# A change to a kernel

A Trainium2 kernel in raw Bass. Each change is traced through the code before it is run; then its result is given, and at the end why.

## The inputs

From the reference program:

~~~python
kernel_name = 'mk_gnn_resnorm_d1_gnn_r64_8cc6f9'
~~~

The reference program's inputs, by name, type and shape:

~~~text
x: float32 [100000, 128]
src: int32 [50000]
dst: int32 [50000]
edge_attr_20: float32 [50000, 20]
edge_weight: float32 [50000]
L0_gnn_W_in2f: float32 [128, 128]
L0_gnn_W_f1: float32 [20, 128]
L0_gnn_b_f1: float32 [128]
L0_gnn_W_f2: float32 [128, 128]
L0_gnn_b_f2: float32 [128]
L0_gnn_W_o1: float32 [128, 128]
L0_gnn_b_o1: float32 [128]
L0_gnn_W_o2: float32 [128, 128]
L0_gnn_b_o2: float32 [128]
~~~

## The kernel

This version passes the check below. Parts that the changes do not touch are left out, as marked.

~~~python
import concourse.bass as bass
from concourse import mybir
from contextlib import ExitStack
def gnn_resnorm_kernel(nc, x, dstT, src, srcT, attrT, weightT, W_in2f, W_f1, b_f1, W_f2, b_f2,
                       W_o1, b_o1, W_o2, b_o2, out):
    f32, bf16, i32 = mybir.dt.float32, mybir.dt.bfloat16, mybir.dt.int32
    ALU = mybir.AluOpType
    ACT = mybir.ActivationFunctionType
    N, F = x.shape
    R, E = attrT.shape
    TE, NTILES = dstT.shape
    T = 4
    GE = T * TE
    NG = E // GE
    U = 4
    V = 6
    VS = 3
    NI = NG // U
    LEAD = 9
    NM = NI - LEAD
    assert NI * U == NG and NG * GE == E and NTILES * TE == E and F == 128
    MIX = ((0, (0, 1)), (1, (2,)), (2, (3, 4)), (3, (5,)))
    RING = (LEAD + 1) * U
    assert V % VS == 0 and V % 2 == 0 and 0 <= NG - NM * V <= U
    DUMP = GE
    CN = 12
    Q = CN // 4
    NCH = N // (128 * CN)
    NPP = NCH * CN
    ND = 128 * NPP
    TP, TN = 80, 2
    assert ND + TP * TN == N
    NS = 4
    KN = NCH // NS
    assert Q * NS % 6 == 0
    assert NCH == KN * NS + 1
    LOG2 = 0.6931471805599453
    EPS = 1e-5
# ... lines 39 to 44 left out
    def chunked(a):
        return a[0:ND, :].rearrange("(p c) f -> p (c f)", c=NPP)
    def rest(a):
        return a[ND:N, :].rearrange("(p c) f -> p (c f)", c=TN)
    x_ch, agg_ch, out_ch = chunked(x), chunked(agg_dram), chunked(out)
    def wait(engine, semaphore, count):
        if not isinstance(count, int) or count > 0:
# ... lines 52 to 57 stand in the diff
            return ctx.enter_context(nc.sbuf_tensor(name, shape, dt))
        def sem(name):
            return ctx.enter_context(nc.semaphore(name))
        w_in = sb("w_in", [F, F])
        w_f1 = sb("w_f1", [R, F])
        w_f2 = sb("w_f2", [F, F])
        w_o1 = sb("w_o1", [F, F])
# ... lines 65 to 74 stand in the diff
        ident = sb("ident", [128, 128])
        zeros = sb("zeros", [128, ZN * F])
        weight = sb("weight", [TE, NTILES])
        src_col = sb("src_col", [TE, NTILES], i32)
        src_f = sb("src_f", [TE, NTILES])
        dump_i = sb("dump_i", [TE, T], i32)
        dump = sb("dump", [TE, T])
        not_after = sb("not_after", [TE, GE])
        dst_idx = [sb(f"dst_idx{j}", [TE, T], i32) for j in range(U)]
        attr = [sb(f"attr{j}", [R, GE]) for j in range(U)]
        xg = [sb(f"xg{j}", [TE, T, F]) for j in range(U)]
# ... lines 86 to 92 stand in the diff
        same = [sb(f"same{k}", [TE, SAME_AT[T]]) for k in range(2)]
        rank = [sb(f"rank{k}", [TE, T]) for k in range(2)]
        dumped = sb("dumped", [TE, T])
        agg_idx = [sb(f"agg_idx{v}", [TE, T], i32) for v in range(VS)]
        sums = [sb(f"sums{v}", [TE, T, F]) for v in range(VS)]
# ... lines 98 to 104 stand in the diff
        dmean = sb("dmean", [128, CN])
        msum = [sb(f"msum{k}", [128, CN]) for k in range(2)]
        m2 = sb("m2", [128, CN])
        var = [sb(f"var{k}", [128, CN]) for k in range(2)]
# ... lines 109 to 119 stand in the diff
        dst_in = [sem(f"dst_in{j}") for j in range(U)]
        src_in = [sem(f"src_in{v}") for v in range(VS)]
        attr_in = [sem(f"attr_in{j}") for j in range(U)]
        xg_in = [sem(f"xg_in{j}") for j in range(U)]
        zeroed = sem("zeroed")
        added = sem("added")
        xn_in = [sem(f"xn_in{s}") for s in range(NS)]
        an_in = [sem(f"an_in{s}") for s in range(NS)]
        out_done = [sem(f"out_done{s}") for s in range(NS)]
        zeros_set = sem("zeros_set")
        pool_consts = sem("pool_consts")
        dve_consts = sem("dve_consts")
        left_ready = sem("left_ready")
        split_step = sem("split_step")
# ... lines 134 to 136 left out
        z1_ready = sem("z1_ready")
        abs1_ready = sem("abs1_ready")
        e1_ready = sem("e1_ready")
        l1_ready = sem("l1_ready")
        s1_ready = sem("s1_ready")
        xtp_ready = sem("xtp_ready")
        xt_ready = sem("xt_ready")
# ... lines 144 to 157 stand in the diff
        l2_ready = sem("l2_ready")
        s2_ready = sem("s2_ready")
        y_ready = sem("y_ready")
        xy_ready = sem("xy_ready")
# ... lines 162 to 174 stand in the diff
        N_WEIGHTS = 9
        def batch(k, s, q, back):
            n = Q * s + q - back
            turns = n // (Q * NS)
            n -= turns * Q * NS
            return NS * (k + turns) + n // Q, n // Q, n % Q, Q * NS * (k + turns) + n
        def b_slot(s, q):
            return (Q * s + q) % 2
        def z_slot(s, q):
            return (Q * s + q) % 3
        def real(*at_batch):
            return not isinstance(at_batch[3], int) or at_batch[3] >= 0
        def node_loop(engine, step):
            for s in range(NS):
                for q in range(Q):
                    step(0, s, q)
            with engine.Fori(1, KN) as k:
                for s in range(NS):
                    for q in range(Q):
                        step(k, s, q)
            for q in range(Q):
                step(KN, 0, q)
        LAST = (KN, 0, Q - 1)
        REST = Q * NCH
        RS, RB = 1, REST % 2
        block = ctx.enter_context(nc.Block())
        @block.sync
        def _(sp):
            for j in range(U):
                sp.dma_start(dst_idx[j][:, :], dstT[:, j * T:(j + 1) * T]).then_inc(dst_in[j], 16)
                sp.dma_start(attr[j][:, :], attrT[:, j * GE:(j + 1) * GE]).then_inc(attr_in[j], 16)
            for t, a in ((w_f1, W_f1), (w_in, W_in2f), (w_f2, W_f2), (w_o1, W_o1), (w_o2, W_o2)):
# ... lines 207 to 222 stand in the diff
                sp.wait_ge(z1_ready, U * i + j + 1)
                sp.dma_start(attr[j][:, :], attrT[:, bass.ds((i + 1) * U * GE + j * GE, GE)]).then_inc(attr_in[j], 16)
            def next_back(s, b):
                m = V * s + b
                sp.wait_ge(same_ready, m + 1)
                sp.dma_start(src_row[b % VS][:, :],
                             src[bass.ds((m + VS) * GE, GE)].partition_broadcast(128)).then_inc(src_in[b % VS], 16)
            zero_ch = agg_dram[0:NZ * 128 * ZN, :].rearrange("(p c) f -> p (c f)", p=128)
            sp.wait_ge(zeros_set, 1)
            sp.dma_start(agg_dram[NZ * 128 * ZN:N + DUMP, :].rearrange("(p c) f -> p (c f)", c=ZN),
                         zeros[0:ZREST // ZN, :]).then_inc(zeroed, 16)
            def zero(n):
                sp.dma_start(zero_ch[:, bass.ds(n * ZN * F, ZN * F)], zeros[:, :]).then_inc(zeroed, 16)
            for n in range(NZ % LEAD):
                zero(n)
            with sp.Fori(0, LEAD) as i:
                for j in range(U):
                    for n in range(j * (NZ // LEAD) // U, (j + 1) * (NZ // LEAD) // U):
                        zero(i * (NZ // LEAD) + NZ % LEAD + n)
                    next_front(i, j)
            with sp.Fori(0, NM - 1) as s:
                for j, backs in MIX:
                    next_front(LEAD + s, j)
# ... lines 246 to 249 left out
            def load_x(c, s):
                sp.dma_start(xn[s][:, :, :].rearrange("p c f -> p (c f)"),
                             x_ch[:, bass.ds(c * CN * F, CN * F)]).then_inc(xn_in[s], 16)
            def load_agg(c, s):
                sp.dma_start(an[s][:, :, :].rearrange("p c f -> p (c f)"),
                             agg_ch[:, bass.ds(c * CN * F, CN * F)]).then_inc(an_in[s], 16)
            def store(c, s):
                sp.dma_start(out_ch[:, bass.ds(c * CN * F, CN * F)],
                             rows_out[s][:, :, :].rearrange("p c f -> p (c f)")).then_inc(out_done[s], 16)
            def step(c, s):
                if not isinstance(c, int) or c >= 2:
                    sp.wait_ge(rows_ready, c - 1)
# ... lines 262 to 268 stand in the diff
                load_x(s, s)
            sp.wait_ge(added, 16 * NTILES)
            for s in range(NS):
                load_agg(s, s)
            for s in range(NS):
                step(s, s)
            with sp.Fori(1, KN - 1) as k:
                for s in range(NS):
                    step(NS * k + s, s)
            for s in range(NS):
                step(NS * (KN - 1) + s, s)
                if s == RS:
                    sp.dma_start(an[RS][0:TP, 0:TN, :].rearrange("p c f -> p (c f)"), rest(agg_dram)).then_inc(an_in[RS], 16)
            step(NCH - 1, 0)
            sp.dma_start(xn[RS][0:TP, 0:TN, :].rearrange("p c f -> p (c f)"), rest(x)).then_inc(xn_in[RS], 16)
            sp.wait_ge(rows_ready, NCH - 1)
            store(NCH - 2, (NCH - 2) % NS)
            sp.wait_ge(rows_ready, NCH)
            store(NCH - 1, 0)
            sp.wait_ge(rows_ready, NCH + 1)
            sp.dma_start(rest(out), rows_out[RS][0:TP, 0:TN, :].rearrange("p c f -> p (c f)")).then_inc(out_done[RS], 16)
            for s in range(NS):
                sp.wait_ge(out_done[s], 16 * (KN + (s in (0, RS))))
        @block.gpsimd
        def _(pool):
            def gather(i, j, tiles):
                for t in tiles:
                    pool.indirect_dma_start(
                        out=xg[j][:, t, :], out_offset=None, in_=x,
                        in_offset=bass.IndirectOffsetOnAxis(ap=dst_idx[j][:, t:t + 1], axis=0),
                    ).then_inc(xg_in[j], 16)
            def ready_to_gather(i, j):
                pool.wait_ge(dst_in[j], 16 * (i + 1))
                wait(pool, xtp_ready, U * (i - 1) + j + 1)
                pool.sem_inc(gather_turns, 1)
            def add(s, b):
# ... lines 305 to 307 left out
                wait(pool, added, 16 * T * m)
                pool.sem_inc(add_turns, 1)
                for t in range(T):
                    pool.indirect_dma_start(
                        out=agg_dram, in_=sums[b % VS][:, t, :], in_offset=None,
                        out_offset=bass.IndirectOffsetOnAxis(ap=agg_idx[b % VS][:, t:t + 1], axis=0),
                        compute_op=ALU.add,
# ... lines 315 to 322 left out
            pool.affine_select(out=not_after[:, :], in_=not_after[:, :], compare_op=ALU.is_ge, fill=0.0,
                               base=GE - TE, pattern=[[-1, GE]], channel_multiplier=1).then_inc(pool_consts, 1)
            pool.iota(dump_i[:, :], pattern=[[TE, T]], base=N, channel_multiplier=1).then_inc(pool_consts, 1)
# ... lines 326 to 328 left out
            with pool.Fori(1, LEAD + 1) as i:
# ... lines 330 to 333 left out
            pool.sem_inc(add_turns, 1)
            def add_and_gather(s):
                for b in range(V):
                    add(s, b)
                    for g in range(b * U * T // V, (b + 1) * U * T // V):
                        if g % T == 0:
                            ready_to_gather(LEAD + s + 1, g // T)
                        gather(LEAD + s + 1, g // T, (g % T,))
            add_and_gather(0)
            with pool.Fori(1, NM - 1) as s:
                add_and_gather(s)
# ... lines 345 to 356 stand in the diff
            with pool.Fori(1, KN) as k:
                for s in range(NS):
                    normalise(NS * k + s, s, k)
            normalise(NCH - 1, 0, KN)
            normalise(NCH, RS, KN, TP, TN)
        @block.tensor
# ... lines 363 to 372 stand in the diff
                wait(pe, s1_ready, n)
                nc.tensor.matmul(z1_ps[:, 0:GE], w_f1[:, :], attr[j][:, :], start=True, stop=True).then_inc(z1_ready, 1)
                pe.wait_ge(xg_in[j], 16 * T * (i + 1))
                wait(pe, xt_ready, n)
                for t in range(T):
                    last = nc.tensor.transpose(xt_ps[:, t * TE:(t + 1) * TE], xg[j][:, t, :], ident[0:TE, 0:TE])
                last.then_inc(xtp_ready, 1)
            def message(i, j):
# ... lines 381 to 398 stand in the diff
                wait(pe, sums_ready, m)
                for t in range(T):
                    for u in range(t, T):
                        last = nc.tensor.matmul(
                            sum_ps[0:TE, t * F:(t + 1) * F],
# ... lines 404 to 448 stand in the diff
                                            start=False, stop=(t == tiles - 1), skip_group_check=True)
# ... lines 450 to 464 stand in the diff
        @block.scalar
        def _(act):
            act.preload_act_table_set("natural_log_exp_and_others")
            act.wait_ge(weights_in, 16 * N_WEIGHTS)
            def abs1(i, j):
                n = U * i + j
                act.wait_ge(z1_ready, n + 1)
                wait(act, s1_ready, n)
                nc.scalar.activation(e1[:, :], z1_ps[:, 0:GE], ACT.Abs, bias=bf1_col[:, :]).then_inc(abs1_ready, 1)
            def exp1(i, j):
                act.wait_ge(abs1_ready, U * i + j + 1)
                nc.scalar.activation(e1[:, :], e1[:, :], ACT.Exp, scale=-1.0).then_inc(e1_ready, 1)
            def copy_xt(i, j):
                n = U * i + j
                act.wait_ge(xtp_ready, n + 1)
                wait(act, hp_ready, n - 1)
                nc.scalar.activation(xt[j % 2][:, :], xt_ps[:, 0:GE], ACT.Copy).then_inc(xt_ready, 1)
# ... lines 482 to 490 stand in the diff
            def copy_sums(s, b):
                m = V * s + b
                act.wait_ge(sump_ready, m + 1)
                wait(act, added, 16 * T * (m - VS + 1))
                nc.scalar.activation(sums[b % VS][:, :, :].rearrange("p t f -> p (t f)"), sum_ps[0:TE, :],
                                     ACT.Copy).then_inc(sums_ready, 1)
            def front(i, j):
                abs1(*after(i, j))
                exp1(*after(i, j))
                copy_xt(*after(i, j))
                ln1(*after(i, j))
                copy_h(i, j)
            def both(s, last=False):
                for j, backs in MIX:
                    if last and j == U - 1:
                        copy_h(LEAD + s, j)
                    else:
                        front(LEAD + s, j)
# ... lines 509 to 514 left out
            for j in range(U):
                front(0, j)
            with act.Fori(1, LEAD) as i:
                for j in range(U):
                    front(i, j)
            both(0)
            with act.Fori(1, NM - 1) as s:
                both(s)
# ... lines 523 to 533 stand in the diff
                wait(act, s2_ready, b - 2)
                nc.scalar.activation(e2[z][:, 0:W], z2_ps[z][:, 0:W], ACT.Abs, bias=bo1_col[:, :]).then_inc(abs2_ready, 1)
            def exp2(c, s, q, b, W=512):
                z = z_slot(s, q)
                act.wait_ge(abs2_ready, b + 1)
                nc.scalar.activation(e2[z][:, 0:W], e2[z][:, 0:W], ACT.Exp, scale=-1.0).then_inc(e2_ready, 1)
            def ln2(c, s, q, b, W=512):
                z = z_slot(s, q)
                act.wait_ge(e2_ready, b + 1)
                nc.scalar.activation(e2[z][:, 0:W], e2[z][:, 0:W], ACT.Ln, bias=1.0).then_inc(l2_ready, 1)
# ... lines 544 to 568 stand in the diff
            rough_rstd(NCH, RS, TP, TN)
        @block.vector
        def _(dve):
            nc.vector.memset(zeros[:, :], 0.0).then_inc(zeros_set, 1)
            nc.vector.memset(ones3[:, :], 1.0)
            dve.wait_ge(weights_in, 16 * N_WEIGHTS)
            nc.vector.tensor_scalar(neg_bf1[:, :], bf1_col[:, :], -1.0, None, ALU.mult)
            nc.vector.tensor_scalar(neg_bo1[:, :], bo1_col[:, :], -1.0, None, ALU.mult)
# ... lines 577 to 597 stand in the diff
                wait(dve, w_ready, n - 1)
# ... lines 599 to 611 stand in the diff
                dve.wait_ge(src_in[b % VS], 16 * (V // VS * s + b // VS + 1))
                wait(dve, sump_ready, m - 1)
                for u in range(T):
                    last = nc.vector.scalar_tensor_tensor(
                        same[b % 2][:, SAME_AT[u]:SAME_AT[u + 1]], src_row[b % VS][0:TE, 0:TE * (u + 1)],
                        src_f[:, bass.ds(T * m + u, 1)], not_after[:, GE - TE * (u + 1):GE],
                        ALU.is_equal, ALU.mult, accum_out=rank[b % 2][:, u:u + 1])
                last.then_inc(same_ready, 1)
            def index(s, b):
                m = V * s + b
                dve.wait_ge(same_ready, m + 1)
                nc.vector.scalar_tensor_tensor(dumped[:, :], rank[b % 2][:, :], 1.5, dump[:, :],
                                               ALU.is_gt, ALU.mult).then_inc(dumped_ready, 1)
                dve.wait_ge(dumped_ready, m + 1)
# ... lines 626 to 647 stand in the diff
            both(0)
# ... lines 649 to 654 stand in the diff
            def softplus2(c, s, q, b, W=512):
                p, z = b_slot(s, q), z_slot(s, q)
                dve.wait_ge(l2_ready, b + 1)
                wait(dve, y_ready, b - 1)
                nc.vector.scalar_tensor_tensor(s2[p][:, 0:W], z2_ps[z][:, 0:W], neg_bo1[:, :], e2[z][:, 0:W],
                                               ALU.max, ALU.add).then_inc(s2_ready, 1)
            def residual(c, s, q, b, loads, P=128, tiles=4):
                rows = xn[s][0:P, 4 * q:4 * q + tiles, :]
                if q == 0:
                    dve.wait_ge(xn_in[s], 16 * loads)
                dve.wait_ge(y_ready, b + 1)
                nc.vector.tensor_tensor(rows, y_ps[b_slot(s, q)][0:P, 0:tiles * F].rearrange("p (t f) -> p t f", t=tiles),
                                        rows, ALU.add).then_inc(xy_ready, 1)
            def statistics(c, s, q, b, P=128, tiles=4):
                dve.wait_ge(xy_ready, b + 1)
                for r in range(4 * q, 4 * q + tiles):
                    last = nc.vector.bn_stats(stats[0:P, r, :], xn[s][0:P, r, :])
                last.then_inc(stats_ready, 1)
# ... lines 673 to 753 stand in the diff
    import numpy as _np
    import concourse.bacc as _bacc
    from concourse import mybir as _mybir
    from concourse.bass_utils import run_bass_kernel_spmd as _run
    TILE = 125
    def tiled(a):
        return _np.ascontiguousarray(_np.asarray(a).reshape(-1, TILE).T)
    arrays = {
# ... lines 762 to 764 left out
        "b_f2": L0_gnn_b_f2, "W_o1": L0_gnn_W_o1, "b_o1": L0_gnn_b_o1, "W_o2": L0_gnn_W_o2, "b_o2": L0_gnn_b_o2,
# ... lines 766 to 774 left out
~~~

## The check

Each version is built for the chip and then run in the instruction-level simulator with its race detector on. The run must end, and the outputs must be finite and agree with the reference within bounds. A version can fail by a data race, a semaphore race, a deadlock, NaN or inf, wrong values, a read of memory that it has not written, or a refusal by the build. The simulator fills memory that was never written with NaN and refuses most reads of bytes that still belong to an earlier tile. The race detector takes semaphore waits and drains, with what follows from them, as order. Queue order serves between TensorE's matmuls and transposes, except in the row-tile case below; on another engine it does not order a compute instruction's write after an earlier compute instruction's read, whatever the distance. It also counts as data races, when nothing orders them, two engines on one PSUM bank and 32-partition quadrant, reads included; two matmuls from different row tiles of one tiling mode into one bank and quadrant; and two Pool instructions in which different Q7 cores both read or both write the same 16 partitions, the cores being counted from each operand's start partition. A wait on an engine's compute instruction covers its earlier compute instructions. Most reads of SBUF or PSUM bytes last written under another tensor's name are refused, padding included.

## Change 1, to the kernel above

~~~diff
--- before.py
+++ after.py
@@ -52,6 +52,8 @@
             engine.wait_ge(semaphore, count)
     def after(i, j):
         return (i, j + 1) if j + 1 < U else (i + 1, 0)
+    def before(i, j):
+        return (i, j - 1) if j > 0 else (i - 1, U - 1)
     ctx = ExitStack()
     with ctx:
         def sb(name, shape, dt=f32):
@@ -65,10 +67,12 @@
         w_o2 = sb("w_o2", [F, F])
         bf1_col = sb("bf1_col", [F, 1])
         bo1_col = sb("bo1_col", [F, 1])
-        b_rows = sb("b_rows", [1, 2, F])
-        c_rows = sb("c_rows", [1, 2, F])
-        c_parts = sb("c_parts", [1, 2, 3, F], bf16)
-        c3 = sb("c3", [3, 2, T, F], bf16)
+        bf2_col = sb("bf2_col", [F, 1])
+        bo2_row = sb("bo2_row", [1, F])
+        cf_col = sb("cf_col", [F, 1])
+        c_row = sb("c_row", [1, F])
+        c_parts = sb("c_parts", [1, 3, F], bf16)
+        c3 = sb("c3", [3, T, F], bf16)
         ones3 = sb("ones3", [3, 128], bf16)
         neg_bf1, neg_bo1 = sb("neg_bf1", [F, 1]), sb("neg_bo1", [F, 1])
         left_f1, left_o1 = sb("left_f1", [F, 1]), sb("left_o1", [F, 1])
@@ -86,7 +90,8 @@
         e1 = sb("e1", [F, GE])
         s1 = [sb(f"s1_{k}", [F, GE]) for k in range(2)]
         xt = [sb(f"xt{k}", [F, GE]) for k in range(2)]
-        h = sb("h", [TE, T, F])
+        h = sb("h", [F, GE])
+        mt = [sb(f"mt{k}", [F, GE]) for k in range(2)]
         msg = sb("msg", [128, RING * T * F])
         src_row = [sb(f"src_row{v}", [128, GE], i32) for v in range(VS)]
         SAME_AT = [TE * t * (t + 1) // 2 for t in range(T + 1)]
@@ -98,7 +103,6 @@
         xn = [sb(f"xn{s}", [128, CN, F]) for s in range(NS)]
         an, rows_out = ([msg[:, n * CN * F:(n + 1) * CN * F].rearrange("p (c f) -> p c f", c=CN)
                          for n in range(a, a + NS)] for a in (0, NS))
-        at = [sb(f"at{k}", [F, 512]) for k in range(2)]
         s2 = [sb(f"s2_{k}", [F, 512]) for k in range(2)]
         e2 = [sb(f"e2_{k}", [F, 512]) for k in range(3)]
         stats = sb("stats", [128, CN, 6])
@@ -109,11 +113,11 @@
         rstd0 = [sb(f"rstd0_{k}", [128, CN]) for k in range(2)]
         newton = sb("newton", [128, CN])
         rstd = [sb(f"rstd{k}", [128, CN]) for k in range(2)]
-        nmr = [sb(f"nmr{k}", [128, CN]) for k in range(2)]
+        nmean = [sb(f"nmean{k}", [128, CN]) for k in range(2)]
         bank = [ctx.enter_context(nc.psum_tensor(f"bank{n}", [128, 512], f32)) for n in range(8)]
-        z1_ps, xt_ps, h_ps, w_ps, sum_ps = bank[0:5]
+        z1_ps, xt_ps, h_ps, w_ps, m_ps, sum_ps = bank[0:6]
         c_ps = bank[7]
-        at_ps, z2_ps, y_ps = bank[0:2], bank[2:5], bank[5:7]
+        z2_ps, y_ps = bank[0:3], bank[3:5]
         weights_in = sem("weights_in")
         edges_in = sem("edges_in")
         c3_in = sem("c3_in")
@@ -144,14 +148,14 @@
         hp_ready = sem("hp_ready")
         h_ready = sem("h_ready")
         w_ready = sem("w_ready")
+        mt_ready = sem("mt_ready")
+        mp_ready = sem("mp_ready")
         msg_ready = sem("msg_ready")
         same_ready = sem("same_ready")
         dumped_ready = sem("dumped_ready")
         agg_idx_ready = sem("agg_idx_ready")
         sump_ready = sem("sump_ready")
         sums_ready = sem("sums_ready")
-        atp_ready = sem("atp_ready")
-        at_ready = sem("at_ready")
         z2_ready = sem("z2_ready")
         abs2_ready = sem("abs2_ready")
         e2_ready = sem("e2_ready")
@@ -162,13 +166,13 @@
         stats_ready = sem("stats_ready")
         moments_ready = sem("moments_ready")
         square_ready = sem("square_ready")
-        m2_ready = sem("m2_ready")
+        newton_turns = sem("newton_turns")
         newton_1_ready = sem("newton_1_ready")
         newton_2_ready = sem("newton_2_ready")
         var_ready = sem("var_ready")
         lnvar_ready = sem("lnvar_ready")
         rough_ready = sem("rough_ready")
-        rstd_ready = sem("rstd_ready")
+        newton_3_ready = sem("newton_3_ready")
         norm_ready = sem("norm_ready")
         rows_ready = sem("rows_ready")
         normalise_turns = sem("normalise_turns")
@@ -207,16 +211,15 @@
                 sp.dma_start(t[:, :], a).then_inc(weights_in, 16)
             sp.dma_start(bf1_col[:, :], b_f1.rearrange("(p a) -> p a", a=1)).then_inc(weights_in, 16)
             sp.dma_start(bo1_col[:, :], b_o1.rearrange("(p a) -> p a", a=1)).then_inc(weights_in, 16)
-            sp.dma_start(b_rows[:, 0, :], b_f2.rearrange("(a n) -> a n", a=1)).then_inc(weights_in, 16)
-            sp.dma_start(b_rows[:, 1, :], b_o2.rearrange("(a n) -> a n", a=1)).then_inc(weights_in, 16)
+            sp.dma_start(bf2_col[:, :], b_f2.rearrange("(p a) -> p a", a=1)).then_inc(weights_in, 16)
+            sp.dma_start(bo2_row[:, :], b_o2.rearrange("(a n) -> a n", a=1)).then_inc(weights_in, 16)
             sp.dma_start(weight[:, :], weightT).then_inc(edges_in, 16)
             sp.dma_start(src_col[:, :], srcT).then_inc(edges_in, 16)
             for v in range(VS):
                 sp.dma_start(src_row[v][:, :], src[v * GE:(v + 1) * GE].partition_broadcast(128)).then_inc(src_in[v], 16)
             sp.wait_ge(c_parts_ready, 1)
-            for k in range(2):
-                for t in range(T):
-                    sp.dma_start(c3[:, k, t, :], c_parts[0:1, k, :, :]).then_inc(c3_in, 16)
+            for t in range(T):
+                sp.dma_start(c3[:, t, :], c_parts[0:1, :, :]).then_inc(c3_in, 16)
             def next_front(i, j):
                 sp.wait_ge(xg_in[j], 16 * T * (i + 1))
                 sp.dma_start(dst_idx[j][:, :], dstT[:, bass.ds((i + 1) * U * T + j * T, T)]).then_inc(dst_in[j], 16)
@@ -262,7 +265,7 @@
                     store(c - 2, (s - 2) % NS)
                     if not isinstance(c, int) or c + 2 < NCH:
                         load_x(c + 2, (s + 2) % NS)
-                sp.wait_ge(atp_ready, Q * (c + 1))
+                sp.wait_ge(z2_ready, Q * (c + 1))
                 if not isinstance(c, int) or c + 4 < NCH:
                     load_agg(c + 4, s)
             for s in range(NS):
@@ -345,12 +348,26 @@
             for b in range(NG - V * (NM - 1)):
                 add(NM - 1, b)
             def normalise(c, s, stores, P=128, C=CN):
+                r0, nt = rstd0[s % 2][0:P, 0:C], newton[0:P, 0:C]
+                pool.wait_ge(rough_ready, c + 1)
+                pool.sem_inc(newton_turns, 1)
+                nc.gpsimd.tensor_tensor(nt, r0, r0, ALU.mult).then_inc(newton_1_ready, 1)
+                nc.gpsimd.tensor_scalar(nmean[s % 2][0:P, 0:C], msum[s % 2][0:P, 0:C], -0.5, None, ALU.mult)
+                pool.wait_ge(newton_1_ready, c + 1)
+                pool.sem_inc(newton_turns, 1)
+                nc.gpsimd.tensor_tensor(nt, nt, var[s % 2][0:P, 0:C], ALU.mult).then_inc(newton_2_ready, 1)
+                pool.wait_ge(newton_2_ready, c + 1)
+                pool.sem_inc(newton_turns, 1)
+                nc.gpsimd.tensor_scalar(nt, nt, -0.5 / F, 1.5, ALU.mult, ALU.add).then_inc(newton_3_ready, 1)
+                pool.wait_ge(newton_3_ready, c + 1)
+                pool.sem_inc(newton_turns, 1)
+                nc.gpsimd.tensor_tensor(rstd[s % 2][0:P, 0:C], nt, r0, ALU.mult).then_inc(norm_ready, 1)
                 wait(pool, out_done[s], 16 * stores)
                 pool.wait_ge(norm_ready, c + 1)
                 pool.sem_inc(normalise_turns, 1)
                 for r in range(C):
-                    last = nc.gpsimd.tensor_scalar(rows_out[s][0:P, r, :], xn[s][0:P, r, :], rstd[s % 2][0:P, r:r + 1],
-                                                   nmr[s % 2][0:P, r:r + 1], ALU.mult, ALU.add)
+                    last = nc.gpsimd.tensor_scalar(rows_out[s][0:P, r, :], xn[s][0:P, r, :], nmean[s % 2][0:P, r:r + 1],
+                                                   rstd[s % 2][0:P, r:r + 1], ALU.add, ALU.mult)
                 last.then_inc(rows_ready, 1)
             for s in range(NS):
                 normalise(s, s, 0)
@@ -363,10 +380,9 @@
         def _(pe):
             pe.wait_ge(weights_in, 16 * N_WEIGHTS)
             pe.wait_ge(dve_consts, 1)
-            nc.tensor.matmul(c_ps[0:1, 0:F], left_f1[:, :], w_f2[:, :], start=True, stop=True)
-            nc.tensor.matmul(c_ps[0:1, F:2 * F], left_o1[:, :], w_o2[:, :], start=True, stop=True).then_inc(left_ready, 1)
+            nc.tensor.matmul(c_ps[:, F:F + 1], w_f2[:, :], left_f1[:, :], start=True, stop=True)
+            nc.tensor.matmul(c_ps[0:1, 0:F], left_o1[:, :], w_o2[:, :], start=True, stop=True).then_inc(left_ready, 1)
             pe.wait_ge(pool_consts, 5)
-            pe.wait_ge(c3_in, 16 * 2 * T)
             def filter_in(i, j):
                 n = U * i + j
                 pe.wait_ge(attr_in[j], 16 * (i + 1))
@@ -381,18 +397,18 @@
                 n = U * i + j
                 pe.wait_ge(xt_ready, n + 1)
                 wait(pe, h_ready, n)
+                nc.tensor.matmul(h_ps[:, 0:GE], w_in[:, :], xt[j % 2][:, :], start=True, stop=True).then_inc(hp_ready, 1)
+                wait(pe, mt_ready, n)
+                pe.wait_ge(s1_ready, n + 1)
+                nc.tensor.matmul(w_ps[:, 0:GE], w_f2[:, :], s1[j % 2][:, :], start=True, stop=True).then_inc(w_ready, 1)
+            def message_out(i, j):
+                n = U * i + j
+                pe.wait_ge(mt_ready, n + 1)
+                wait(pe, msg_ready, n)
                 for t in range(T):
-                    last = nc.tensor.matmul(h_ps[0:TE, t * F:(t + 1) * F], xt[j % 2][:, t * TE:(t + 1) * TE],
-                                            w_in[:, :], start=True, stop=True)
-                last.then_inc(hp_ready, 1)
-                wait(pe, msg_ready, n)
-                pe.wait_ge(s1_ready, n + 1)
-                nc.tensor.matmul(w_ps[0:TE, :], ones3[:, 0:TE], c3[:, 0, :, :].rearrange("p t f -> p (t f)"),
-                                 start=True, stop=False, skip_group_check=True)
-                for t in range(T):
-                    last = nc.tensor.matmul(w_ps[0:TE, t * F:(t + 1) * F], s1[j % 2][:, t * TE:(t + 1) * TE], w_f2[:, :],
-                                            start=False, stop=(t == T - 1), skip_group_check=True)
-                last.then_inc(w_ready, 1)
+                    last = nc.tensor.matmul(m_ps[0:TE, t * F:(t + 1) * F], mt[j % 2][:, t * TE:(t + 1) * TE],
+                                            w_o1[:, :], start=True, stop=True)
+                last.then_inc(mp_ready, 1)
             def sum_group(s, b):
                 m = V * s + b
                 pe.wait_ge(same_ready, m + 1)
@@ -404,45 +420,44 @@
                             same[b % 2][:, SAME_AT[u] + t * TE:SAME_AT[u] + (t + 1) * TE],
                             msg[0:TE, bass.ds((m % RING) * (T * F) + u * F, F)], start=(u == t), stop=(u == T - 1))
                 last.then_inc(sump_ready, 1)
+            def front(i, j, first=False, last=False):
+                if not last:
+                    filter_in(*after(i, j))
+                message(i, j)
+                if not first:
+                    message_out(*before(i, j))
             filter_in(0, 0)
             for j in range(U):
-                filter_in(*after(0, j))
-                message(0, j)
+                front(0, j, first=(j == 0))
             with pe.Fori(1, LEAD) as i:
                 for j in range(U):
-                    filter_in(*after(i, j))
-                    message(i, j)
+                    front(i, j)
             def both(s, last=False):
                 for j, backs in MIX:
-                    if not (last and j == U - 1):
-                        filter_in(*after(LEAD + s, j))
-                    message(LEAD + s, j)
+                    front(LEAD + s, j, last=(last and j == U - 1))
                     for b in backs:
                         sum_group(s, b)
             both(0)
             with pe.Fori(1, NM - 1) as s:
                 both(s)
             both(NM - 1, last=True)
+            message_out(NI - 1, U - 1)
             for b in range(V, NG - V * (NM - 1)):
                 sum_group(NM - 1, b)
             pe.wait_ge(sums_ready, NG)
+            pe.wait_ge(c3_in, 16 * T)
             def transpose_agg(c, s, q, b, k, P=128, tiles=4):
                 pe.wait_ge(an_in[s], 16 * (k + 1))
-                wait(pe, at_ready, b - 1)
+                wait(pe, s2_ready, b - 2)
                 for t in range(tiles):
-                    last = nc.tensor.transpose(at_ps[b_slot(s, q)][:, t * P:(t + 1) * P], an[s][0:P, 4 * q + t, :],
+                    last = nc.tensor.transpose(z2_ps[z_slot(s, q)][:, t * P:(t + 1) * P], an[s][0:P, 4 * q + t, :],
                                                ident[0:P, 0:P])
-                last.then_inc(atp_ready, 1)
-            def hidden(c, s, q, b, W=512):
-                pe.wait_ge(at_ready, b + 1)
-                wait(pe, s2_ready, b - 2)
-                p, z = b_slot(s, q), z_slot(s, q)
-                nc.tensor.matmul(z2_ps[z][:, 0:W], w_o1[:, :], at[p][:, 0:W], start=True, stop=True).then_inc(z2_ready, 1)
+                last.then_inc(z2_ready, 1)
             def update(c, s, q, b, P=128, tiles=4):
                 pe.wait_ge(s2_ready, b + 1)
                 wait(pe, xy_ready, b - 1)
                 p = b_slot(s, q)
-                nc.tensor.matmul(y_ps[p][0:P, 0:tiles * F], ones3[:, 0:P], c3[:, 1, 0:tiles, :].rearrange("p t f -> p (t f)"),
+                nc.tensor.matmul(y_ps[p][0:P, 0:tiles * F], ones3[:, 0:P], c3[:, 0:tiles, :].rearrange("p t f -> p (t f)"),
                                  start=True, stop=False, skip_group_check=True)
                 for t in range(tiles):
                     last = nc.tensor.matmul(y_ps[p][0:P, t * F:(t + 1) * F], s2[p][:, t * P:(t + 1) * P], w_o2[:, :],
@@ -450,15 +465,11 @@
                 last.then_inc(y_ready, 1)
             def step(k, s, q):
                 transpose_agg(*batch(k, s, q, 0), k)
-                for stage, back in ((hidden, 1), (update, 3)):
-                    if real(*batch(k, s, q, back)):
-                        stage(*batch(k, s, q, back))
+                if real(*batch(k, s, q, 2)):
+                    update(*batch(k, s, q, 2))
             node_loop(pe, step)
             the_rest = (NCH, RS, 0, REST)
             transpose_agg(*the_rest, KN, TP, TN)
-            hidden(*batch(*LAST, 0))
-            update(*batch(*LAST, 2))
-            hidden(*the_rest, TP * TN)
             update(*batch(*LAST, 1))
             update(*batch(*LAST, 0))
             update(*the_rest, TP, TN)
@@ -482,9 +493,8 @@
             def copy_h(i, j):
                 n = U * i + j
                 act.wait_ge(hp_ready, n + 1)
-                wait(act, msg_ready, n)
-                nc.scalar.activation(h[:, :, :].rearrange("p t f -> p (t f)"), h_ps[0:TE, :],
-                                     ACT.Copy).then_inc(h_ready, 1)
+                wait(act, mt_ready, n)
+                nc.scalar.activation(h[:, :], h_ps[:, 0:GE], ACT.Copy).then_inc(h_ready, 1)
             def ln1(i, j):
                 act.wait_ge(e1_ready, U * i + j + 1)
                 nc.scalar.activation(e1[:, :], e1[:, :], ACT.Ln, bias=1.0).then_inc(l1_ready, 1)
@@ -523,11 +533,6 @@
             both(NM - 1, last=True)
             for b in range(V, NG - V * (NM - 1)):
                 copy_sums(NM - 1, b)
-            def copy_at(c, s, q, b, W=512):
-                p = b_slot(s, q)
-                act.wait_ge(atp_ready, b + 1)
-                wait(act, z2_ready, b - 1)
-                nc.scalar.activation(at[p][:, 0:W], at_ps[p][:, 0:W], ACT.Copy).then_inc(at_ready, 1)
             def abs2(c, s, q, b, W=512):
                 z = z_slot(s, q)
                 act.wait_ge(z2_ready, b + 1)
@@ -544,25 +549,21 @@
             def rough_rstd(c, s, P=128, C=CN):
                 r0 = rstd0[s % 2][0:P, 0:C]
                 act.wait_ge(var_ready, c + 1)
-                nc.scalar.activation(r0, var[s % 2][0:P, 0:C], ACT.Ln).then_inc(lnvar_ready, 1)
+                nc.scalar.activation(r0, var[s % 2][0:P, 0:C], ACT.Ln, scale=1.0 / F).then_inc(lnvar_ready, 1)
                 act.wait_ge(lnvar_ready, c + 1)
                 nc.scalar.activation(r0, r0, ACT.Exp, scale=-0.5).then_inc(rough_ready, 1)
             def step(k, s, q):
-                for stage, back in ((copy_at, 0), (abs2, 1), (ln2, 2), (exp2, 1)):
+                for stage, back in ((abs2, 0), (ln2, 1), (exp2, 0)):
                     if real(*batch(k, s, q, back)):
                         stage(*batch(k, s, q, back))
-                c, cs, cq, b = batch(k, s, q, 5)
+                c, cs, cq, b = batch(k, s, q, 4)
                 if cq == Q - 1 and real(c, cs, cq, b):
                     rough_rstd(c, cs)
             node_loop(act, step)
             the_rest = (NCH, RS, 0, REST)
-            copy_at(*the_rest, TP * TN)
-            abs2(*batch(*LAST, 0))
-            ln2(*batch(*LAST, 1))
-            exp2(*batch(*LAST, 0))
             abs2(*the_rest, TP * TN)
+            ln2(*batch(*LAST, 0))
             exp2(*the_rest, TP * TN)
-            ln2(*batch(*LAST, 0))
             rough_rstd(NCH - 2, NS - 1)
             ln2(*the_rest, TP * TN)
             rough_rstd(NCH - 1, 0)
@@ -577,21 +578,21 @@
             nc.vector.tensor_scalar(left_f1[:, :], bf1_col[:, :], -LOG2, None, ALU.add)
             nc.vector.tensor_scalar(left_o1[:, :], bo1_col[:, :], -LOG2, None, ALU.add).then_inc(dve_consts, 1)
             dve.wait_ge(left_ready, 1)
-            nc.vector.tensor_tensor(c_rows[:, :, :], c_ps[0:1, 0:2 * F].rearrange("p (k f) -> p k f", k=2),
-                                    b_rows[:, :, :], ALU.add).then_inc(split_step, 1)
+            nc.vector.tensor_tensor(cf_col[:, :], c_ps[:, F:F + 1], bf2_col[:, :], ALU.add).then_inc(dve_consts, 1)
+            nc.vector.tensor_tensor(c_row[:, :], c_ps[0:1, 0:F], bo2_row[:, :], ALU.add).then_inc(split_step, 1)
             for part in range(3):
                 dve.wait_ge(split_step, 1 + 2 * part)
-                nc.vector.tensor_copy(c_parts[:, :, part, :], c_rows[:, :, :]).then_inc(
+                nc.vector.tensor_copy(c_parts[:, part, :], c_row[:, :]).then_inc(
                     c_parts_ready if part == 2 else split_step, 1)
                 if part < 2:
                     dve.wait_ge(split_step, 2 + 2 * part)
-                    nc.vector.tensor_tensor(c_rows[:, :, :], c_rows[:, :, :], c_parts[:, :, part, :],
+                    nc.vector.tensor_tensor(c_row[:, :], c_row[:, :], c_parts[:, part, :],
                                             ALU.subtract).then_inc(split_step, 1)
             dve.wait_ge(edges_in, 16 * 2)
             nc.vector.tensor_copy(src_f[:, :], src_col[:, :]).then_inc(dve_consts, 1)
             dve.wait_ge(pool_consts, 5)
             nc.vector.tensor_copy(dump[:, :], dump_i[:, :]).then_inc(dve_consts, 1)
-            dve.wait_ge(dve_consts, 3)
+            dve.wait_ge(dve_consts, 4)
             def softplus1(i, j):
                 n = U * i + j
                 dve.wait_ge(l1_ready, n + 1)
@@ -599,13 +600,19 @@
                 nc.vector.scalar_tensor_tensor(s1[j % 2][:, :], z1_ps[:, 0:GE], neg_bf1[:, :], e1[:, :],
                                                ALU.max, ALU.add).then_inc(s1_ready, 1)
             def message(i, j):
-                dve.wait_ge(h_ready, U * i + j + 1)
-                dve.wait_ge(w_ready, U * i + j + 1)
-                ring = ((U * i + j) % RING) * (T * F)
+                n = U * i + j
+                dve.wait_ge(h_ready, n + 1)
+                dve.wait_ge(w_ready, n + 1)
+                wait(dve, mp_ready, n - 1)
+                nc.vector.scalar_tensor_tensor(mt[j % 2][:, :], w_ps[:, 0:GE], cf_col[:, :], h[:, :],
+                                               ALU.add, ALU.mult).then_inc(mt_ready, 1)
+            def weigh(i, j):
+                n = U * i + j
+                dve.wait_ge(mp_ready, n + 1)
                 for t in range(T):
-                    last = nc.vector.scalar_tensor_tensor(
-                        msg[0:TE, bass.ds(ring + t * F, F)], w_ps[0:TE, t * F:(t + 1) * F],
-                        weight[:, bass.ds(U * T * i + T * j + t, 1)], h[:, t, :], ALU.mult, ALU.mult)
+                    last = nc.vector.tensor_scalar(
+                        msg[0:TE, bass.ds((n % RING) * (T * F) + t * F, F)], m_ps[0:TE, t * F:(t + 1) * F],
+                        weight[:, bass.ds(T * n + t, 1)], None, ALU.mult)
                 last.then_inc(msg_ready, 1)
             def mark(s, b):
                 m = V * s + b
@@ -626,22 +633,23 @@
                 wait(dve, added, 16 * T * (m - VS + 1))
                 nc.vector.tensor_tensor(agg_idx[b % VS][:, :], dumped[:, :], src_f[:, bass.ds(T * m, T)],
                                         ALU.max).then_inc(agg_idx_ready, 1)
-            def front(i, j):
-                softplus1(*after(i, j))
+            def front(i, j, first=False, last=False):
+                if not last:
+                    softplus1(*after(i, j))
                 message(i, j)
+                if not first:
+                    weigh(*before(i, j))
             def both(s, last=False):
                 for j, backs in MIX:
                     mark(s, backs[0])
-                    if not (last and j == U - 1):
-                        softplus1(*after(LEAD + s, j))
-                    message(LEAD + s, j)
+                    front(LEAD + s, j, last=(last and j == U - 1))
                     index(s, backs[0])
                     for b in backs[1:]:
                         mark(s, b)
                         index(s, b)
             softplus1(0, 0)
             for j in range(U):
-                front(0, j)
+                front(0, j, first=(j == 0))
             with dve.Fori(1, LEAD) as i:
                 for j in range(U):
                     front(i, j)
@@ -649,6 +657,7 @@
             with dve.Fori(1, NM - 1) as s:
                 both(s)
             both(NM - 1, last=True)
+            weigh(NI - 1, U - 1)
             for b in range(V, NG - V * (NM - 1)):
                 mark(NM - 1, b)
                 index(NM - 1, b)
@@ -673,81 +682,46 @@
             def moments(c, s, P=128, C=CN):
                 mean_e, m2_e, mean_o, m2_o = (stats[0:P, 0:C, m] for m in (1, 2, 4, 5))
                 dve.wait_ge(stats_ready, Q * (c + 1) if P == 128 else REST + 1)
+                wait(dve, norm_ready, c - 1)
                 nc.vector.tensor_tensor(dmean[0:P, 0:C], mean_e, mean_o, ALU.subtract)
                 nc.vector.tensor_tensor(msum[s % 2][0:P, 0:C], mean_e, mean_o, ALU.add)
-                nc.vector.tensor_tensor(m2[0:P, 0:C], m2_e, m2_o, ALU.add).then_inc(moments_ready, 1)
+                nc.vector.scalar_tensor_tensor(m2[0:P, 0:C], m2_e, F * EPS, m2_o, ALU.add, ALU.add).then_inc(moments_ready, 1)
             def square_dmean(c, s, P=128, C=CN):
                 dve.wait_ge(moments_ready, c + 1)
                 nc.vector.tensor_tensor(dmean[0:P, 0:C], dmean[0:P, 0:C], dmean[0:P, 0:C], ALU.mult).then_inc(square_ready, 1)
-            def join_m2(c, s, P=128, C=CN):
+            def variance(c, s, P=128, C=CN):
                 dve.wait_ge(square_ready, c + 1)
-                nc.vector.scalar_tensor_tensor(m2[0:P, 0:C], dmean[0:P, 0:C], F / 4.0, m2[0:P, 0:C],
-                                               ALU.mult, ALU.add).then_inc(m2_ready, 1)
-            def variance(c, s, P=128, C=CN):
-                dve.wait_ge(m2_ready, c + 1)
-                wait(dve, rstd_ready, c - 1)
-                nc.vector.tensor_scalar(var[s % 2][0:P, 0:C], m2[0:P, 0:C], 1.0 / F, EPS,
-                                        ALU.mult, ALU.add).then_inc(var_ready, 1)
-            def newton_1(c, s, P=128, C=CN):
-                r0 = rstd0[s % 2][0:P, 0:C]
-                dve.wait_ge(rough_ready, c + 1)
-                nc.vector.tensor_tensor(newton[0:P, 0:C], r0, r0, ALU.mult).then_inc(newton_1_ready, 1)
-            def newton_2(c, s, P=128, C=CN):
-                dve.wait_ge(newton_1_ready, c + 1)
-                nc.vector.scalar_tensor_tensor(newton[0:P, 0:C], newton[0:P, 0:C], -0.5, var[s % 2][0:P, 0:C],
-                                               ALU.mult, ALU.mult).then_inc(newton_2_ready, 1)
-            def newton_3(c, s, P=128, C=CN):
-                dve.wait_ge(newton_2_ready, c + 1)
-                wait(dve, rows_ready, c - 1)
-                nc.vector.scalar_tensor_tensor(rstd[s % 2][0:P, 0:C], newton[0:P, 0:C], 1.5, rstd0[s % 2][0:P, 0:C],
-                                               ALU.add, ALU.mult).then_inc(rstd_ready, 1)
-            def shift(c, s, P=128, C=CN):
-                dve.wait_ge(rstd_ready, c + 1)
-                nc.vector.scalar_tensor_tensor(nmr[s % 2][0:P, 0:C], msum[s % 2][0:P, 0:C], -0.5, rstd[s % 2][0:P, 0:C],
-                                               ALU.mult, ALU.mult).then_inc(norm_ready, 1)
+                nc.vector.scalar_tensor_tensor(var[s % 2][0:P, 0:C], dmean[0:P, 0:C], F / 4.0, m2[0:P, 0:C],
+                                               ALU.mult, ALU.add).then_inc(var_ready, 1)
             def chunk_work(k, s, q, parts):
                 for back, part in parts:
                     c, cs, cq, b = batch(k, s, q, back)
                     if cq == Q - 1 and real(c, cs, cq, b):
                         part(c, cs)
             def step(k, s, q):
+                if real(*batch(k, s, q, 1)):
+                    softplus2(*batch(k, s, q, 1))
+                chunk_work(k, s, q, ((3, moments),))
                 if real(*batch(k, s, q, 2)):
-                    softplus2(*batch(k, s, q, 2))
-                chunk_work(k, s, q, ((7, shift), (4, moments), (5, variance), (6, newton_1)))
-                if real(*batch(k, s, q, 3)):
-                    turn = k if Q * s + q >= 3 else k - 1
-                    residual(*batch(k, s, q, 3), turn + 1)
-                chunk_work(k, s, q, ((4, square_dmean), (6, newton_2)))
-                if real(*batch(k, s, q, 3)):
-                    statistics(*batch(k, s, q, 3))
-                chunk_work(k, s, q, ((4, join_m2), (6, newton_3)))
+                    turn = k if Q * s + q >= 2 else k - 1
+                    residual(*batch(k, s, q, 2), turn + 1)
+                chunk_work(k, s, q, ((3, square_dmean),))
+                if real(*batch(k, s, q, 2)):
+                    statistics(*batch(k, s, q, 2))
+                chunk_work(k, s, q, ((3, variance),))
             node_loop(dve, step)
-            the_rest, last, before = (NCH, RS, 0, REST), (NCH - 1, 0), (NCH - 2, NS - 1)
-            residual(*batch(*LAST, 2), KN + 1)
-            shift(NCH - 3, NS - 2)
-            moments(*before)
-            softplus2(*batch(*LAST, 1))
-            square_dmean(*before)
-            statistics(*batch(*LAST, 2))
-            join_m2(*before)
+            the_rest, last = (NCH, RS, 0, REST), (NCH - 1, 0)
+            softplus2(*batch(*LAST, 0))
             residual(*batch(*LAST, 1), KN + 1)
-            variance(*before)
-            softplus2(*batch(*LAST, 0))
             statistics(*batch(*LAST, 1))
+            softplus2(*the_rest, TP * TN)
             residual(*batch(*LAST, 0), KN + 1)
-            newton_1(*before)
-            softplus2(*the_rest, TP * TN)
-            newton_2(*before)
             statistics(*batch(*LAST, 0))
-            newton_3(*before)
+            for part in (moments, square_dmean, variance):
+                part(*last)
             residual(*the_rest, KN + 1, TP, TN)
-            shift(*before)
-            for part in (moments, square_dmean, join_m2, variance):
-                part(*last)
             statistics(*the_rest, TP, TN)
-            for part in (newton_1, newton_2, newton_3, shift):
-                part(*last)
-            for part in (moments, square_dmean, join_m2, variance, newton_1, newton_2, newton_3, shift):
+            for part in (moments, square_dmean, variance):
                 part(NCH, RS, TP, TN)
 def kernel(x, src, dst, edge_attr_20, edge_weight, L0_gnn_W_in2f, L0_gnn_W_f1, L0_gnn_b_f1, L0_gnn_W_f2,
            L0_gnn_b_f2, L0_gnn_W_o1, L0_gnn_b_o1, L0_gnn_W_o2, L0_gnn_b_o2):
~~~

### Trace

1. Hunks in order.
- `before(i, j)` is a new index helper.
- `b_rows`, `c_rows` and the k dimension of `c3` give way to `bf2_col`, `bo2_row`, `cf_col` and `c_row`.
- `h` becomes [F, GE]; `mt` x2 is new; `at` is gone; `nmr` becomes `nmean`.
- Banks: z1, xt, h, w, m, sum are 0 to 5, `z2_ps` 0 to 2, `y_ps` 3 and 4, `c_ps` 7.
- New semaphores: mt, mp, newton_3, newton_turns. Gone: atp, at, m2, rstd.
- SP: bias loads, four c3 loads, `z2_ready` guards `load_agg`.
- Pool takes over Newton. PE gains `message_out`; the aggregate's transpose goes straight into z2.
- ACT loses `copy_at`. DVE gains `weigh`, and its node pipeline shortens.

2. Is the algebra kept? `matmul(h_ps, w_in, xt)` gives w_in.T @ xt, [F, edges]; `w_f2`, `s1` likewise. `cf_col` is w_f2.T @ left_f1 + b_f2. Then mt.T @ w_o1, scaled by the edge weight, is summed. W_o1 is linear, so transposing the aggregate yields z2. `var` now holds F*(variance+eps): m2_e + F*EPS + m2_o + dmean²*F/4. Ln has scale 1/F and Newton has -0.5/F, 1.5. Rows are (x - mean)*rstd. The values agree.

3. Setup. `weights_in` gets 5 + 4 = 9 loads. `dve_consts` goes left_o1 1, cf_col 2, src_f 3, dump 4, all from DVE, and the wait asks 4, which covers `cf_col`. `c_row` and `c_parts` alternate through split_step 1, 2, 3, 4, 5. c3 gets 4*16 = 64, and PE waits `16 * T` before any `update`. In `c_ps`, the second start=True clears bits, not the data of column F, as the Trainium skill's PSUM page states, and nothing accumulates there. The DVE adds take one PSUM input each.

4. Space: `mt` adds 4000 bytes per partition, `at` frees 4096, and the other buffers shrink. This closes.

5. Front buffers for group n. `h_ps` is rewritten after h_ready n, and `w_ps` after mt_ready n. `m_ps` is rewritten after msg_ready n, so weigh(n-1) has read it. `h` is rewritten after mt_ready n. `mt[j % 2]` is rewritten after mp_ready n-1, so matmul n-2 is done. `s1` is guarded by w_ready n-1 and `xt` by hp_ready n-1. U = 4 keeps parity across iterations. before(i,0) gives slot 3, parity 1, the one that message(i-1,3) wrote.

6. Does the front deadlock? PE: filter_in(n+1), message(n), message_out(n-1). DVE: softplus1(n+1), message(n), weigh(n-1). message(n) on PE needs mt_ready n, from DVE's previous turn. message_out(n-1) needs that and msg_ready n-1, weigh(n-2), also from the previous turn. DVE's weigh(n-1) needs only PE's message_out(n-1), which precedes this turn's sum groups. At n=0 both skip the last part; at the end PE issues message_out(99) and DVE weigh(99), taking NI=25. No cycle.

7. `sum_group` waits only same_ready and sums_ready, never msg_ready, so msg is ordered by DVE placing `mark(m)` after the weigh of m. Does the one-group delay break this? The assert 0 <= 4NI - 6(NI-9) <= 4 allows NI = 25 to 27. Before mark(s,0) the weighed groups run to 36+4s-2; the mark is for 6s. For s=0: 34 against 0. For s=8: 66 against 48. For s=15: 94 against 90; then mark 91 has 95, mark 92 also 95, marks 93 and 94 have 96 and 97, mark 95 has 97. Groups 96 to 99 are marked after `weigh(NI - 1, U - 1)`. For NI=27, NM=18, s=17: 102 against 102, mark 103 has 103, mark 104 has 103 weighed.

8. That last figure needs care. For NI=27, at s=17 front j=0 weighs 103, and mark(17,2), m=104, is issued before front j=1, with 104 unweighed. So NI=27 would race, and the printed asserts allow it. NI=26, s=16: before it 98 against 96; 97 has 99, 98 has 99, 99 has 100, 100 has 101, 101 has 101. That closes. E itself is 50000, by the printed shapes of `src` and `edge_attr_20`. NI=27 means E=54000, NI=25 means E=50000, the round count; N = 160+1536*(4KN+1) admits 100000 with KN=16. The old order with NI=27 had 104 messages (0..103) before mark 102 and 0..104 before mark 104. 50000 is taken.

9. Msg ring: weigh n overwrites group n-40. At s=1, j=1 n=40 replaces group 0, while mark(1,0) has waited sump_ready 5. The slack grows with s.

10. Phase change. PE waits sums_ready NG. That follows every ACT PSUM read, and through same_ready NG every DVE read, weigh(99) included. Banks 0 to 4 are free. `an` and `rows_out` lie in msg under the same tensor; load_agg waits for all adds.

11. Node slots. transpose(b) waits s2_ready b-2, so softplus2(b-3), and abs2 behind it, left z2. e2 has the same guard. `s2` is guarded by y_ready b-1 and `y_ps` by xy_ready b-1. PE step b does update(b-2), after DVE's softplus2(b-2) in step b-1. DVE step b does softplus2(b-1) after ACT's ln2(b-1). These advance. SP's z2_ready 3(c+1) now means that all three transposes read `an[s]`.

12. `stats` is single. statistics(3c) comes in step 3c+2, where moments(c-1) also stands, but first; statistics waits xy_ready of a residual issued after moments. The write is ordered after the read. `dmean` and `m2`: variance(c-1) in step 3c+2 precedes statistics 3c+2 in step 3c+4, whose stats_ready moments(c) awaits.

13. Double buffers: moments(c) waits norm_ready c-1, so Pool finished reading msum, var and rstd0 of c-2; ACT's read of var precedes rough_ready. Pool reads var and msum after rough_ready c+1, behind var_ready. Pool's `nmean` and `rstd` overwrite values read by rows of c-2; the newton_1 wait in normalise(c-1) covers those rows. `newton` is rewritten after norm_ready c was awaited. Chained Pool operations each wait, all from partition 0, with SBUF operands only.

14. Tail, KN=16, NCH=65. The loop ends at batch 194: updates to 192, softplus2 to 193, residual to 192, variance to c=63, rough_rstd to c=62. PE then does transpose 195 and updates 193 to 195. ACT does abs2 195, ln2 194, exp2 195, rough 63, ln2 195, rough 64 and the rest. DVE does softplus2 194, residual 193, softplus2 195, residual 194, chunk 64, then the rest. softplus2(195) needs rough 63, whose variance is already issued. moments(64) needs norm_ready 63 from Pool chunk 62; its chain is independent. The slot for 195 is z 0, b 1, and an_in[1] expects 16*17. All are met.

15. Weighing: no fault is found for 25 or 26 iterations. The riskiest access is PE's read of msg in `sum_group`, ordered by `pe.wait_ge(same_ready, m + 1)` behind the delayed `weigh`; it closes with two or more groups of margin at NI=25. The forecast is a pass.

Verdict before the run: it passes the check (chance of passing: 86 in 100).

### Result

The version passed the check.

## Why change 1 passed

A near version failed with a data race:

~~~text
RaceCondition: Single-core race (core 0)
WRITE(nmean) without proper synchronization with prior op READ(nmean) which is Pool instruction #816, but this WRITE is only synchronized with Pool instructions through #815.
Prior Instruction I-1215 :  PL TensorScalarPtr out=[dt.float32@msg_set+6144:[[20480, 128], [1, 128]]] in=[dt.float32@xn0_set:[[1536, 128], [1, 128]], dt.float32@nmean_set:[[12, 128], [1, 1]], dt.float32@rstd_set:[[12, 128], [1, 1]]] op0=AluOpType.add reverse0=False op1=AluOpType.mult reverse1=False apply_transpose=False is_tensor_scalar_addr=False is_scalar_tensor_tensor=False is_tensor_tensor_scan=False negate_second_output=False 
[cut]
~~~

From that version to this one:

~~~diff
--- before.py
+++ after.py
@@ -113,6 +113,6 @@
         rstd0 = [sb(f"rstd0_{k}", [128, CN]) for k in range(2)]
         newton = sb("newton", [128, CN])
-        rstd = sb("rstd", [128, CN])
-        nmean = sb("nmean", [128, CN])
+        rstd = [sb(f"rstd{k}", [128, CN]) for k in range(2)]
+        nmean = [sb(f"nmean{k}", [128, CN]) for k in range(2)]
         bank = [ctx.enter_context(nc.psum_tensor(f"bank{n}", [128, 512], f32)) for n in range(8)]
         z1_ps, xt_ps, h_ps, w_ps, m_ps, sum_ps = bank[0:6]
@@ -353,5 +353,5 @@
                 pool.sem_inc(newton_turns, 1)
                 nc.gpsimd.tensor_tensor(nt, r0, r0, ALU.mult).then_inc(newton_1_ready, 1)
-                nc.gpsimd.tensor_scalar(nmean[0:P, 0:C], msum[s % 2][0:P, 0:C], -0.5, None, ALU.mult)
+                nc.gpsimd.tensor_scalar(nmean[s % 2][0:P, 0:C], msum[s % 2][0:P, 0:C], -0.5, None, ALU.mult)
                 pool.wait_ge(newton_1_ready, c + 1)
                 pool.sem_inc(newton_turns, 1)
@@ -362,11 +362,11 @@
                 pool.wait_ge(newton_3_ready, c + 1)
                 pool.sem_inc(newton_turns, 1)
-                nc.gpsimd.tensor_tensor(rstd[0:P, 0:C], nt, r0, ALU.mult).then_inc(norm_ready, 1)
+                nc.gpsimd.tensor_tensor(rstd[s % 2][0:P, 0:C], nt, r0, ALU.mult).then_inc(norm_ready, 1)
                 wait(pool, out_done[s], 16 * stores)
                 pool.wait_ge(norm_ready, c + 1)
                 pool.sem_inc(normalise_turns, 1)
                 for r in range(C):
-                    last = nc.gpsimd.tensor_scalar(rows_out[s][0:P, r, :], xn[s][0:P, r, :], nmean[0:P, r:r + 1],
-                                                   rstd[0:P, r:r + 1], ALU.add, ALU.mult)
+                    last = nc.gpsimd.tensor_scalar(rows_out[s][0:P, r, :], xn[s][0:P, r, :], nmean[s % 2][0:P, r:r + 1],
+                                                   rstd[s % 2][0:P, r:r + 1], ALU.add, ALU.mult)
                 last.then_inc(rows_ready, 1)
             for s in range(NS):
~~~

The weakest place is the Pool write of `nmean` in `normalise`. It comes after the wait on `rough_ready` but before `pool.wait_ge(newton_1_ready, c + 1)`. The last Pool self-wait before it is the previous chunk's `pool.wait_ge(norm_ready, c + 1)`. That covers Pool work up to the previous chunk's `rstd` product, not the row instructions after it.

The near version had one `nmean`, which those rows still read. Its message names a row instruction, #816, as the reader, with the write synchronized only through #815. The printed output `msg_set+6144`, column 0 of `nmean` and `xn0` fit row 0 of a slot 0 chunk. #815 is then likely the product that raises `norm_ready`.

Here `nmean[s % 2]` alternates. Chunk c overwrites what chunk c-2's rows read. Those rows precede the instructions of chunk c-1 whose increments Pool has already awaited. Parity also holds in the tail: slots 3, 0 and 1 follow one another.

The deciding rule is the check's: queue order on Pool does not order a compute instruction's write after an earlier compute instruction's read, while a wait on an engine's compute instruction covers its earlier compute instructions. A single `rstd` would probably have been ordered, because its write follows the `newton_1_ready` wait (not run).

On a chip. No chip run of this version is shown, and a pass in the simulator leaves that open.

The trace in hindsight. The forecast was right. Step 13 decided it: it gives the double buffer and says "the newton_1 wait in normalise(c-1) covers those rows", which is the true protection. Step 15 is false in "it closes with two or more groups of margin at NI=25". After `weigh(NI - 1, U - 1)` the weighed groups end at 99, so mark 98 has one group of margin and mark 99 has none; both are still ordered. Step 15 also ranked `msg` as the riskiest access, while the near version broke at `nmean`. Step 8's case is not the checked edge count: with 27 iterations mark 104 would precede weigh 104. Steps 7 and 8 rested on E, which is 50000 by the printed shapes.

To carry over. When per-chunk work moves onto Pool, check each scratch write against the reads issued after the last self-wait: a write ahead of the chunk's first self-wait needs a second buffer, or a wait or an explicit drain that covers the previous chunk's last readers.
